# A change to a kernel

A Trainium2 kernel in raw Bass. Each change is traced through the code before it is run; then its result is given, and at the end why.

## The kernel

This version passes the check below. Parts that the changes do not touch are left out, as marked.

~~~python
from contextlib import ExitStack
import numpy as np
import concourse.bass as bass
from concourse import mybir
FP32 = mybir.dt.float32
FP32R = mybir.dt.float32r
BF16 = mybir.dt.bfloat16
I32 = mybir.dt.int32
ALU = mybir.AluOpType
ACT = mybir.ActivationFunctionType
AX = mybir.AxisListType
def xattn_program(nc, x, ctx, mask, Wq, bq, Wk, bk, Wv, bv, Wo, bo, ln_g, ln_b, out):
    B, S, D = x.shape
    SK = ctx.shape[1]
    H = 16
    DK = D // H
    P = 128
    C = D // P
    HG = H // C
    GK = HG * SK
    T = 4
    ROWS = T * P
    NB = B * S // ROWS
    NT = NB * T
    BB = S // ROWS
    MT = S // P
    HA = 4
    HV = H - HA
    RING = 3
    SCALE = float(np.sqrt(np.float32(DK)))
    NEG = -1e9 * SCALE
    LN_EPS = 1e-5
    SUM_EPS = 1e-9
    STEPS = NB + 3
    LOOP_FROM, LOOP_TO = 3, 3 + (NB - 3) // BB * BB
    x_rows = x.rearrange("b s d -> (b s) d").rearrange("(n p) d -> n p d", p=P)
    out_rows = out.rearrange("b s d -> (b s) d").rearrange("(n p) d -> n p d", p=P)
    es = ExitStack()
    with es:
        def sb(name, shape, dt):
            return es.enter_context(nc.sbuf_tensor(name, shape, dt))
        def sem(name):
            return es.enter_context(nc.semaphore(name))
        ident = sb("ident", [P, P], FP32)
        minus_half = sb("minus_half", [P, 1], FP32)
        ln_eps = sb("ln_eps", [P, 1], FP32)
        WqT_hi = sb("WqT_hi", [P, C, D], FP32R)
        WqT_lo = sb("WqT_lo", [P, C, D], FP32R)
        WoT_hi = sb("WoT_hi", [P, C, D], FP32R)
        WoT_lo = sb("WoT_lo", [P, C, D], FP32R)
        K_hi = sb("K_hi", [P, C, B, SK], FP32R)
        K_lo = sb("K_lo", [P, C, B, SK], FP32R)
        Kd_hi = sb("Kd_hi", [P, C, HG, SK], FP32R)
        Kd_lo = sb("Kd_lo", [P, C, HG, SK], FP32R)
        V_all = sb("V_all", [SK, B, D], FP32)
        V_now = sb("V_now", [SK, D], FP32)
        mask_f = sb("mask_f", [P, MT, SK], FP32)
        mask_bias = sb("mask_bias", [P, MT, SK], BF16)
        qk_bias = sb("qk_bias", [P, 2 * C], FP32)
        bo_row = sb("bo_row", [P, D], FP32)
        g_row = sb("g_row", [P, D], FP32)
        b_row = sb("b_row", [P, D], FP32)
        with nc.sbuf_tensor("WvT_lo", [P, RING, C, D], FP32R) as under_x_bo, \
                nc.sbuf_tensor("WvT_hi", [P, C, D], FP32R) as under_Y:
            WvT_lo, WvT_hi = under_x_bo[:, RING - 1, :, :], under_Y[:, :, :]
        x_bo = sb("x_bo", [P, RING, T, D], FP32)
        Y = sb("Y", [P, T, D], FP32)
        x_in = sb("x_in", [P, T, D], FP32)
        xT_hi = AT_hi = sb("xT_AT_hi", [P, C, ROWS], FP32R)
        xT_lo = AT_lo = sb("xT_AT_lo", [P, C, ROWS], FP32R)
        QT_hi = sb("QT_hi", [P, 2, C, ROWS], FP32R)
        QT_lo = sb("QT_lo", [P, 2, C, ROWS], FP32R)
        E = sb("E", [P, T, H, SK], FP32)
        PT = sb("PT", [P, H, ROWS], FP32)
        rowmax = sb("rowmax", [P, T, H], FP32)
        exp_bias = sb("exp_bias", [P, T, HA], FP32)
        rowsum = sb("rowsum", [P, T, H], FP32)
        rowsum_eps = sb("rowsum_eps", [P, T, H], FP32)
        inv_sum = sb("inv_sum", [P, T, H], FP32)
        bn = sb("bn", [P, T, 6], FP32)
        mean_var = sb("mean_var", [P, T, 2], FP32)
        var_eps = sb("var_eps", [P, T], FP32)
        rstd = sb("rstd", [P, T], FP32)
        W_nat = {n: PT[:, C * i:C * i + C, :] for i, n in enumerate("kvqo")}
        flat = E[:, :, :, :].rearrange("p t h k -> p (t h k)")
        ctx_nat = flat[0:SK, 0:B * D].rearrange("p (b d) -> p b d", b=B)
        qk_nat = flat[0:2 * C, B * D:B * D + P]
        bv_row = V_now[:, :]
        VT = PT[:, 0:C, 0:B * SK]
        ctxT_hi, ctxT_lo = (w[:, :, :].rearrange("p c d -> p (c d)")[:, 0:C * B * SK]
                            .rearrange("p (c n) -> p c n", c=C) for w in (WoT_hi, WoT_lo))
        W_hi = {"q": WqT_hi, "o": WoT_hi, "k": QT_hi[:, 1, :, :],
                "v": WvT_hi}
        W_lo = {"q": WqT_lo, "o": WoT_lo, "k": QT_lo[:, 1, :, :],
                "v": WvT_lo}
        mask_i = Y[:, :, :].rearrange("p t d -> p (t d)")[:, 0:MT * SK].bitcast(I32) \
            .rearrange("p (t k) -> p t k", t=MT)
        banks = [es.enter_context(nc.psum_tensor(f"bank{i}", [P, 4, 512], FP32)) if i == 0 else
                 es.enter_context(nc.psum_tensor(f"bank{i}", [P, 512], FP32)) for i in (0, 4, 5, 6, 7)]
        scores_ps, pt_ps_bank, *turn_banks = banks
        def prep_bank(n):
            if n >= EARLY:
                k = n - EARLY
                return turn_banks[0][:, :] if k < LATE_IN_TURN and k % 2 else pt_ps_bank[:, :]
            return scores_ps[:, n % 5, :] if n % 5 < 4 else pt_ps_bank[:, :]
        def pt_depth(s):
            return 4 if isinstance(s, int) and s == NB + 1 else 1
        def pt_bank(s, g):
            return scores_ps[:, g, :] if pt_depth(s) == 4 else pt_ps_bank[:, :]
        def out_bank(i):
            return turn_banks[i % 3][:, :]
        def xt_bank(i):
            return turn_banks[(T + i) % 3][:, :]
        def q_bank(g):
            return turn_banks[(2 * T + g) % 3][:, :]
        def av_bank(g):
            return turn_banks[(3 * T + g) % 3]
        w_loaded = {n: [sem(f"w{n}_loaded{i}") for i in range(C)] for n in "kvqo"}
        ctx_loaded = sem("ctx_loaded")
        qk_loaded = sem("qk_loaded")
        bv_loaded = sem("bv_loaded")
        bo_loaded = sem("bo_loaded")
        rows_loaded = sem("rows_loaded")
        mask_loaded = sem("mask_loaded")
        ident_zeroed = sem("ident_zeroed")
        ident_ready = sem("ident_ready")
        Kd_zeroed = sem("Kd_zeroed")
        prep_ps = sem("prep_ps")
        prep_act = sem("prep_act")
        prep_dve = sem("prep_dve")
        mask_ready = sem("mask_ready")
        x_loaded = [sem(f"x_loaded{i}") for i in range(T)]
        xt_ps = sem("xt_ps")
        xt_hi = sem("xt_hi")
        xt_lo = sem("xt_lo")
        x_bo_ready = sem("x_bo_ready")
        q_ps = sem("q_ps")
        q_hi = sem("q_hi")
        q_ready = sem("q_ready")
        kd_ready = sem("kd_ready")
        s_ps = sem("s_ps")
        biased = sem("biased")
        max_ready = sem("max_ready")
        exp_bias_ready = sem("exp_bias_ready")
        shifted = sem("shifted")
        exp_ready = sem("exp_ready")
        weighted = sem("weighted")
        sum_ready = sem("sum_ready")
        sum_eps_ready = sem("sum_eps_ready")
        inv_ready = sem("inv_ready")
        probs_ready = sem("probs_ready")
        pt_ps = sem("pt_ps")
        pt_ready = sem("pt_ready")
        v_ready = sem("v_ready")
        av_ps = sem("av_ps")
        at_hi = sem("at_hi")
        at_lo = sem("at_lo")
        out_ps = sem("out_ps")
        y_ready = sem("y_ready")
        bn_ready = sem("bn_ready")
        aggr_turn = sem("aggr_turn")
        stats_ready = sem("stats_ready")
        centered = sem("centered")
        var_eps_ready = sem("var_eps_ready")
        rstd_ready = sem("rstd_ready")
        scaled = sem("scaled")
        normed = sem("normed")
        finished = sem("finished")
        stored = [sem(f"stored{i}") for i in range(T)]
        block = es.enter_context(nc.Block())
        PREP = ([("bias", None, 0)] + [("wT", "q", i) for i in range(C)] + [("ctxT", None, c) for c in range(C)] +
                [("wT", "k", i) for i in range(C)] + [("K", None, g) for g in range(C)])
        EARLY = len(PREP)
        PREP += ([("wT", "v", i) for i in range(C)] + [("VT", None, g) for g in range(C)] +
                 [("V", None, b) for b in range(B)] +
                 [("wT", "o", i) for i in range(C)])
        LATE_IN_TURN = 2 * C
        FILLS_BEHIND = (2, 0, 0, 3, 4, 4, 4, 0)
        assert sum(FILLS_BEHIND) == EARLY and BB == 4
        def fills_behind(unit):
            at = sum(FILLS_BEHIND[:unit])
            return range(at, at + FILLS_BEHIND[unit])
        def readers(use):
            return {"bias": ("dve",), "V": ("dve",), "VT": ("act",)}.get(use[0], ("act", "dve"))
        def prep_count(engine, n):
            return sum(engine in readers(u) for u in PREP[:n])
        def dve_count(kind, w, c):
            return prep_count("dve", PREP.index((kind, w, c)) + 1)
        def valid(tile):
            return not isinstance(tile, int) or 0 <= tile < NT
        def has(b):
            return not isinstance(b, int) or 0 <= b < NB
        def is_last(s, i):
            return isinstance(s, int) and s == STEPS - 1 and i == T - 1
        def steps(engine, step):
            for s in range(1, LOOP_FROM):
                step(s, s % BB)
            with engine.Fori(0, (LOOP_TO - LOOP_FROM) // BB) as i:
                for k in range(LOOP_FROM, LOOP_FROM + BB):
                    step(BB * i + k, k % BB)
            for s in range(LOOP_TO, STEPS):
                step(s, s % BB)
        @block.sync
        def _(sp):
            def load_w(n, w, i):
                sp.dma_start(W_nat[n][:, i, :], w[i * P:i * P + P, :]).then_inc(w_loaded[n][i], 16)
            def load_x(i):
                sp.dma_start(x_in[:, i, :], x_rows[i]).then_inc(x_loaded[i], 16)
            def load_row(n, row, vector):
                sp.dma_start(row, vector.rearrange("(a n) -> a n", a=1).broadcast_to((row.shape[0], D))) \
                    .then_inc(n, 16)
            load_x(0), load_w("q", Wq, 0), load_x(1), load_x(2), load_x(3)
            for i in range(1, C):
                load_w("q", Wq, i)
            sp.dma_start(ctx_nat, ctx.rearrange("b k d -> k b d")).then_inc(ctx_loaded, 16)
            for i in range(C):
                load_w("k", Wk, i)
            load_row(bo_loaded, bo_row[:, :], bo)
            sp.dma_start(mask_i, mask.rearrange("a b (t p) k -> p (a b t) k", p=P)).then_inc(mask_loaded, 16)
            for i in range(C):
                load_w("v", Wv, i)
            load_row(bv_loaded, bv_row, bv)
            for i in range(C):
                load_w("o", Wo, i)
            load_row(rows_loaded, g_row[:, :], ln_g)
            load_row(rows_loaded, b_row[:, :], ln_b)
            def step(s, phase):
                b_out = s - 3
                b_next = s + 1
                def store(i):
                    if has(b_out):
                        if is_last(s, i):
                            sp.wait_ge(finished, 1)
                        else:
                            sp.wait_ge(normed, 4 * b_out + i + 1)
                        sp.dma_start(out_rows[bass.ds(4 * b_out + i, 1)].rearrange("a p d -> p (a d)"),
                                     Y[:, i, :]).then_inc(stored[i], 16)
                def load(i):
                    if has(s) and has(b_next):
                        sp.wait_ge(xt_ps, 4 * s + i + 1)
                        sp.wait_ge(x_bo_ready, 4 * s + i + 1)
                        sp.dma_start(x_in[:, i, :],
                                     x_rows[bass.ds(4 * b_next + i, 1)].rearrange("a p d -> p (a d)")) \
                            .then_inc(x_loaded[i], 16)
                load(0), load(1), load(2), store(0), store(1), load(3), store(2), store(3)
            step(0, 0)
            steps(sp, step)
            for i in range(T):
                sp.wait_ge(stored[i], 16 + 16 * NB)
        @block.tensor
        def _(pe):
            mm = nc.tensor.matmul
            def accumulate(bank, products):
                for n, (a, b) in enumerate(products):
                    last = mm(bank, a, b, start=(n == 0), stop=(n == len(products) - 1))
                return last
            def fill(n):
                kind, w, c = PREP[n]
                bank = prep_bank(n)
                k = n - EARLY
                if k < 0:
                    before = n - 5
                elif k < LATE_IN_TURN:
                    before = n - 2 if k >= 2 else EARLY - 1
                else:
                    before = n - 2 if k == LATE_IN_TURN else n - 1
                if k == 1:
                    pe.wait_ge(q_ready, 2)
                if before >= 0 and PREP[before][0] == "VT":
                    pe.wait_ge(prep_act, prep_count("act", before + 1))
                elif before >= 0:
                    pe.wait_ge(prep_dve, prep_count("dve", before + 1))
                if kind == "bias":
                    pe.wait_ge(qk_loaded, 32)
                    last = nc.tensor.transpose(bank[:, 0:2 * C], qk_nat, ident[0:2 * C, 0:2 * C])
                elif kind == "wT":
                    pe.wait_ge(w_loaded[w][c], 16)
                    for k in range(C):
                        last = nc.tensor.transpose(bank[:, k * P:k * P + P], W_nat[w][:, c, k * P:k * P + P],
                                                   ident[:, :])
                elif kind == "ctxT":
                    if c == 0:
                        pe.wait_ge(ctx_loaded, 16)
                    for b in range(B):
                        last = nc.tensor.transpose(bank[:, b * SK:b * SK + SK],
                                                   ctx_nat[:, b, c * P:c * P + P], ident[0:SK, 0:SK])
                elif kind == "K":
                    pe.wait_ge(prep_dve, max(dve_count("ctxT", None, C - 1), dve_count("wT", "k", c)))
                    products = [(W_hi["k"][:, k, c * P:c * P + P], ctxT_lo[:, k, :]) for k in range(C)]
                    products += [(W_lo["k"][:, k, c * P:c * P + P], ctxT_hi[:, k, :]) for k in range(C)]
                    products += [(W_hi["k"][:, k, c * P:c * P + P], ctxT_hi[:, k, :]) for k in range(C)]
                    last = accumulate(bank[:, 0:B * SK], products)
                elif kind == "VT":
                    pe.wait_ge(prep_dve, dve_count("wT", "v", c))
                    products = [(W_hi["v"][:, k, c * P:c * P + P], ctxT_lo[:, k, :]) for k in range(C)]
                    products += [(W_lo["v"][:, k, c * P:c * P + P], ctxT_hi[:, k, :]) for k in range(C)]
                    products += [(W_hi["v"][:, k, c * P:c * P + P], ctxT_hi[:, k, :]) for k in range(C)]
                    last = accumulate(bank[:, 0:B * SK], products)
                else:
                    pe.wait_ge(prep_act, prep_count("act", PREP.index(("VT", None, C - 1)) + 1))
                    for g in range(C):
                        last = nc.tensor.transpose(bank[0:SK, g * P:g * P + P], VT[:, g, c * SK:c * SK + SK],
                                                   ident[:, :])
                last.then_inc(prep_ps, 1)
            def step(s, phase):
                bx, bs, ba, bo_ = s, s - 1, s - 2, s - 3
                def XT(i):
                    if not has(bx):
                        return
                    pe.wait_ge(x_loaded[i], 16 * bx + 16)
                    if i < 3 and has(bo_):
                        pe.wait_ge(y_ready, 4 * bo_ + i + 2)
                    elif i < 3 and bx:
                        pe.wait_ge(q_ready, 4 * bx)
                    if isinstance(bx, int) and bx == 1 and i == 2:
                        pe.wait_ge(prep_act, prep_count("act", EARLY + LATE_IN_TURN))
                    if i == 3:
                        pe.wait_ge(xt_lo, 4 * bx + 1)
                    for k in range(C):
                        last = nc.tensor.transpose(xt_bank(i)[:, k * P:k * P + P], x_in[:, i, k * P:k * P + P],
                                                   ident[:, :])
                    last.then_inc(xt_ps, 1)
                def Q(g):
                    if not has(bx):
                        return
                    if g == 0:
                        pe.wait_ge(xt_lo, 4 * bx + 4)
                    if g == 3:
                        pe.wait_ge(q_ready, 4 * bx + 1)
                    if isinstance(bx, int) and bx == 0:
                        pe.wait_ge(prep_dve, dve_count("wT", "q", g))
                    last = accumulate(q_bank(g), [(w[:, k, g * P:g * P + P], r[:, k, :])
                                                  for w, r in ((WqT_lo, xT_hi), (WqT_hi, xT_lo), (WqT_hi, xT_hi))
                                                  for k in range(C)])
                    last.then_inc(q_ps, 1)
                def S(t, half):
                    if not has(bs):
                        return
                    tile = 4 * bs + t
                    if t == 0 and half == 0:
                        pe.wait_ge(q_ready, 4 * bs + 4)
                    if not isinstance(tile, int) or tile:
                        pe.wait_ge(biased, 2 * tile - 1 + half)
                    if t == 0 and phase == 1:
                        pe.wait_ge(kd_ready, 2 * (bs // BB) + half + 1)
                    for g in (2 * half, 2 * half + 1):
                        last = accumulate(scores_ps[:, g, 0:GK],
                                          [(q[:, (phase - 1) % 2, g, t * P:t * P + P],
                                            kd[:, g, :, :].rearrange("p j k -> p (j k)"))
                                           for q, kd in ((QT_lo, Kd_hi), (QT_hi, Kd_lo), (QT_hi, Kd_hi))])
                    last.then_inc(s_ps, 1)
                def PTr(t, g):
                    tile = 4 * bs + t - 3
                    if not valid(tile):
                        return
                    if g == 0:
                        pe.wait_ge(probs_ready, tile + 1)
                        if isinstance(tile, int) and tile == 0:
                            pe.wait_ge(prep_dve, prep_count("dve", len(PREP)))
                    if pt_depth(s) == 1 and (not isinstance(tile, int) or tile or g):
                        pe.wait_ge(pt_ready, 4 * tile + g)
                    elif pt_depth(s) == 4:
                        if t == 0:
                            pe.wait_ge(biased, 2 * NT)
                        else:
                            pe.wait_ge(pt_ready, 4 * tile + g - 3)
                    for j in range(HG):
                        last = nc.tensor.transpose(pt_bank(s, g)[0:SK, j * P:j * P + P],
                                                   E[:, (t + 1) % 4, HG * g + j, :], ident[:, :])
                    last.then_inc(pt_ps, 1)
                def AV(g):
                    if not has(ba):
                        return
                    if g == 0:
                        pe.wait_ge(pt_ready, 16 * ba + 16)
                        if phase == 2:
                            pe.wait_ge(v_ready, ba // BB + 1)
                    if g == 3:
                        pe.wait_ge(at_lo, 4 * ba + 1)
                    elif has(bx):
                        pe.wait_ge(q_ready, 4 * bx + g + 2)
                    elif has(bo_):
                        pe.wait_ge(y_ready, 4 * bo_ + (4, 2, 3)[g])
                    for j in range(HG):
                        h = HG * g + j
                        last = mm(av_bank(g)[DK * j:DK * j + DK, :], V_now[:, DK * h:DK * h + DK],
                                  PT[0:SK, h, :], start=True, stop=True, tile_position=(0, DK * j))
                    last.then_inc(av_ps, 1)
                def OUT(i):
                    if not has(bo_):
                        return
                    if i == 0:
                        pe.wait_ge(at_lo, 4 * bo_ + 4)
                    if i == 3:
                        pe.wait_ge(y_ready, 4 * bo_ + 1)
                    last = accumulate(out_bank(i), [(a[:, k, i * P:i * P + P], w[:, k, :])
                                                    for a, w in ((AT_hi, WoT_lo), (AT_lo, WoT_hi), (AT_hi, WoT_hi))
                                                    for k in range(C)])
                    last.then_inc(out_ps, 1)
                def late(n):
                    fill(EARLY + n)
                if isinstance(s, int) and s == 0:
                    for unit in range(2 * T):
                        XT(unit) if unit < T else Q(unit - T)
                        for n in fills_behind(unit):
                            fill(n)
                    pe.wait_ge(prep_dve, prep_count("dve", EARLY))
                    return
                if isinstance(s, int) and s == 1:
                    late(0), late(1), S(0, 0), late(2), S(0, 1), late(3), XT(0), S(1, 0), late(4), S(1, 1)
                    late(5), late(6), late(7), S(2, 0), late(8), XT(1), XT(2), late(9), XT(3), late(10)
                    S(2, 1), late(11), S(3, 0), late(12), Q(0), late(13), Q(1), late(14), Q(2), late(15), Q(3)
                    PTr(3, 0), S(3, 1), PTr(3, 1), PTr(3, 2), PTr(3, 3)
                    return
                if isinstance(s, int) and s == 2:
                    XT(0), S(0, 0), PTr(0, 0), XT(1), S(0, 1), PTr(0, 1), XT(2), XT(3), PTr(0, 2), S(1, 0)
                    S(1, 1), PTr(0, 3), Q(0), PTr(1, 0), Q(1), PTr(1, 1), S(2, 0), PTr(1, 2), S(2, 1)
                    PTr(1, 3), Q(2), PTr(2, 0), PTr(2, 1), S(3, 0), PTr(2, 2), S(3, 1), PTr(2, 3), Q(3), AV(0)
                    PTr(3, 0), AV(1), PTr(3, 1), AV(2), PTr(3, 2), AV(3), PTr(3, 3)
                    return
                if isinstance(s, int) and s == NB:
                    S(0, 0), PTr(0, 0), S(0, 1), PTr(0, 1), OUT(0), PTr(0, 2), S(1, 0), PTr(0, 3), OUT(1)
                    PTr(1, 0), S(1, 1), PTr(1, 1), OUT(2), PTr(1, 2), S(2, 0), PTr(1, 3), OUT(3), PTr(2, 0)
                    S(2, 1), PTr(2, 1), S(3, 0), PTr(2, 2), S(3, 1), PTr(2, 3), AV(0), PTr(3, 0), AV(1)
                    PTr(3, 1), AV(2), PTr(3, 2), AV(3), PTr(3, 3)
                    return
                if isinstance(s, int) and s == NB + 1:
                    PTr(0, 0), PTr(0, 1), PTr(0, 2), PTr(0, 3), OUT(0), OUT(1), OUT(2), OUT(3), PTr(1, 0)
                    PTr(1, 1), PTr(1, 2), PTr(1, 3), PTr(2, 0), PTr(2, 1), PTr(2, 2), PTr(2, 3), AV(0), AV(1)
                    AV(2), AV(3)
                    return
                if isinstance(s, int) and s == NB + 2:
                    OUT(0), OUT(1), OUT(2), OUT(3)
                    return
                S(0, 0), S(0, 1), PTr(0, 0), OUT(0), PTr(0, 1), S(1, 0), S(1, 1), PTr(0, 2), OUT(1), PTr(0, 3)
                OUT(2), PTr(1, 0), OUT(3), PTr(1, 1), XT(0), XT(1), PTr(1, 2), XT(2), S(2, 0), PTr(1, 3)
                XT(3), S(2, 1), S(3, 0), PTr(2, 0), Q(0), PTr(2, 1), Q(1), PTr(2, 2), Q(2), S(3, 1), PTr(2, 3)
                Q(3), AV(0), PTr(3, 0), AV(1), PTr(3, 1), AV(2), PTr(3, 2), AV(3), PTr(3, 3)
            pe.wait_ge(ident_ready, 1)
            step(0, 0)
            steps(pe, step)
        @block.scalar
        def _(act):
            cp = nc.scalar.activation
            act.dma_start(qk_nat[0:C, :], bq.rearrange("(g p) -> g p", p=P)).then_inc(qk_loaded, 16)
            act.dma_start(qk_nat[C:2 * C, :], bk.rearrange("(g p) -> g p", p=P)).then_inc(qk_loaded, 16)
            act.wait_ge(ident_zeroed, 3)
            cp(rstd[:, 0:1], minus_half[:, :], ACT.Exp)
            def fill_out(n):
                kind, w, c = PREP[n]
                if "act" not in readers(PREP[n]):
                    return
                bank = prep_bank(n)
                act.wait_ge(prep_ps, n + 1)
                if (kind, w, c) == ("wT", "v", 0):
                    act.wait_ge(mask_ready, 2)
                if kind == "K":
                    last = cp(K_hi[:, c, :, :].rearrange("p b k -> p (b k)"), bank[:, 0:B * SK],
                              ACT.Identity, bias=qk_bias[:, C + c:C + c + 1])
                elif kind == "VT":
                    last = cp(VT[:, c, :], bank[:, 0:B * SK], ACT.Copy)
                elif kind == "ctxT":
                    last = cp(ctxT_hi[:, c, :], bank[:, 0:B * SK], ACT.Copy)
                else:
                    last = cp(W_hi[w][:, :, c * P:c * P + P], bank.rearrange("p (k r) -> p k r", k=C), ACT.Copy)
                last.then_inc(prep_act, 1)
            def step(s, phase):
                bx, bs, ba, bo_ = s, s - 1, s - 2, s - 3
                def XT_hi(i):
                    if not has(bx):
                        return
                    act.wait_ge(xt_ps, 4 * bx + i + 1)
                    cp(xT_hi[:, :, i * P:i * P + P], xt_bank(i).rearrange("p (k r) -> p k r", k=C),
                       ACT.Copy).then_inc(xt_hi, 1)
                def Q_hi(g):
                    if not has(bx):
                        return
                    act.wait_ge(q_ps, 4 * bx + g + 1)
                    cp(QT_hi[:, phase % 2, g, :], q_bank(g), ACT.Identity, bias=qk_bias[:, g:g + 1]).then_inc(q_hi, 1)
                def K_copy(half):
                    if phase != 0 or not has(s):
                        return
                    if isinstance(s, int) and s == 0:
                        act.wait_ge(prep_dve, dve_count("K", None, 2 * half + 1))
                    else:
                        act.wait_ge(s_ps, 8 * s - 1 + half)
                    groups = slice(2 * half, 2 * half + 2)
                    for src, dst in ((K_hi, Kd_hi), (K_lo, Kd_lo)):
                        for j in range(HG):
                            rows = slice(DK * j, DK * j + DK)
                            last = cp(dst[rows, groups, j, :],
                                      src[rows, groups, bass.ds(s // BB, 1), :]
                                      .rearrange("p g b k -> p g (b k)").bitcast(FP32), ACT.Copy)
                    last.then_inc(kd_ready, 1)
                def exponent(t):
                    tile = 4 * bs + t - 1
                    if not valid(tile):
                        return
                    act.wait_ge(shifted, tile + 1)
                    act.wait_ge(exp_bias_ready, tile + 1)
                    i = (t + 3) % 4
                    for h in range(HV, H):
                        cp(E[:, i, h, :], E[:, i, h, :], ACT.Exp, scale=1.0 / SCALE,
                           bias=exp_bias[:, i, h - HV:h - HV + 1])
                    e = E[:, i, 0:HV, :]
                    cp(e, e, ACT.Exp, scale=1.0 / SCALE).then_inc(exp_ready, 1)
                def PT_out(t, g):
                    tile = 4 * bs + t - 3
                    if not valid(tile):
                        return
                    act.wait_ge(pt_ps, 4 * tile + g + 1)
                    i = (t + 1) % 4
                    cp(PT[0:SK, HG * g:HG * g + HG, i * P:i * P + P],
                       pt_bank(s, g)[0:SK, :].rearrange("p (j r) -> p j r", j=HG), ACT.Copy).then_inc(pt_ready, 1)
                def V_copy():
                    if phase != 2 or not has(ba):
                        return
                    if isinstance(ba, int) and ba == 0:
                        act.wait_ge(prep_dve, dve_count("V", None, B - 1))
                    else:
                        act.wait_ge(av_ps, 4 * ba)
                    cp(V_now[:, :], V_all[:, bass.ds(ba // BB, 1), :].rearrange("p b d -> p (b d)"),
                       ACT.Copy).then_inc(v_ready, 1)
                def AV_hi(g):
                    if not has(ba):
                        return
                    act.wait_ge(av_ps, 4 * ba + g + 1)
                    cp(AT_hi[:, g, :], av_bank(g)[:, :], ACT.Copy).then_inc(at_hi, 1)
                def LN_scale(i):
                    if not has(bo_):
                        return
                    act.wait_ge(centered, 4 * bo_ + i + 1)
                    act.wait_ge(rstd_ready, 4 * bo_ + i + 1)
                    cp(Y[:, i, :], Y[:, i, :], ACT.Copy, scale=rstd[:, i:i + 1]).then_inc(scaled, 1)
                def late_hi(n):
                    fill_out(EARLY + n)
                if isinstance(s, int) and s == 0:
                    act.wait_ge(Kd_zeroed, 2)
                    for unit in range(2 * T):
                        if unit == T:
                            act.wait_ge(prep_dve, 1)
                        XT_hi(unit) if unit < T else Q_hi(unit - T)
                        for n in fills_behind(unit):
                            fill_out(n)
                            if PREP[n] == ("K", None, 1):
                                K_copy(0)
                            if PREP[n] == ("K", None, 3):
                                K_copy(1)
                    return
                if isinstance(s, int) and s == 1:
                    late_hi(0), late_hi(1), late_hi(2), late_hi(3), XT_hi(0), late_hi(4), late_hi(5)
                    late_hi(6), late_hi(7), exponent(1), XT_hi(1), XT_hi(2), exponent(2), XT_hi(3)
                    late_hi(12), late_hi(13), Q_hi(0), Q_hi(1), late_hi(14), exponent(3), Q_hi(2), late_hi(15)
                    PT_out(3, 0), Q_hi(3), PT_out(3, 1), PT_out(3, 2), PT_out(3, 3)
                    return
                if isinstance(s, int) and s == 2:
                    XT_hi(0), PT_out(0, 0), XT_hi(1), PT_out(0, 1), XT_hi(2), XT_hi(3), PT_out(0, 2)
                    exponent(0), PT_out(0, 3), exponent(1), PT_out(1, 0), PT_out(1, 1), PT_out(1, 2)
                    exponent(2), PT_out(1, 3), Q_hi(0), Q_hi(1), PT_out(2, 0), Q_hi(2), PT_out(2, 1), V_copy()
                    PT_out(2, 2), PT_out(2, 3), exponent(3), Q_hi(3), PT_out(3, 0), AV_hi(0), AV_hi(1)
                    PT_out(3, 1), PT_out(3, 2), AV_hi(2), AV_hi(3), PT_out(3, 3)
                    return
                if isinstance(s, int) and s == NB:
                    PT_out(0, 0), exponent(0), PT_out(0, 1), PT_out(0, 2), PT_out(0, 3), exponent(1)
                    PT_out(1, 0), PT_out(1, 1), PT_out(1, 2), PT_out(1, 3), exponent(2), PT_out(2, 0)
                    PT_out(2, 1), LN_scale(0), PT_out(2, 2), LN_scale(1), PT_out(2, 3), exponent(3)
                    PT_out(3, 0), AV_hi(0), PT_out(3, 1), AV_hi(1), PT_out(3, 2), AV_hi(2), AV_hi(3)
                    PT_out(3, 3), LN_scale(2), LN_scale(3)
                    return
                if isinstance(s, int) and s == NB + 1:
                    PT_out(0, 0), PT_out(0, 1), PT_out(0, 2), exponent(0), PT_out(0, 3), PT_out(1, 0)
                    PT_out(1, 1), PT_out(1, 2), PT_out(1, 3), PT_out(2, 0), PT_out(2, 1), PT_out(2, 2)
                    PT_out(2, 3), LN_scale(0), AV_hi(0), AV_hi(1), LN_scale(1), AV_hi(2), AV_hi(3)
# ... lines 574 to 587 left out
        def _(dve):
            tt = nc.vector.tensor_tensor
            for i in range(T):
                dve.sem_inc(stored[i], 16)
            for kd in (Kd_hi, Kd_lo):
                nc.vector.memset(kd[:, :, :, :].bitcast(FP32), 0.0).then_inc(Kd_zeroed, 1)
            def fill_out(n):
                kind, w, c = PREP[n]
# ... lines 596 to 611 left out
                elif kind == "V":
                    dve.wait_ge(bv_loaded, 16)
                    last = tt(V_all[:, c, :], bank[0:SK, :], bv_row, ALU.add)
                else:
                    dve.wait_ge(prep_act, prep_count("act", n + 1))
                    cols = slice(c * P, c * P + P)
                    last = tt(W_lo[w][:, :, cols], bank.rearrange("p (k r) -> p k r", k=C),
                              W_hi[w][:, :, cols].bitcast(FP32), ALU.subtract)
                last.then_inc(prep_dve, 1)
            def masks():
                dve.wait_ge(mask_loaded, 16)
                nc.vector.tensor_copy(mask_f[:, :, :], mask_i).then_inc(mask_ready, 1)
                dve.wait_ge(mask_ready, 1)
                nc.vector.tensor_scalar(mask_bias[:, :, :], mask_f[:, :, :], 0.0, NEG,
                                        ALU.is_equal, ALU.mult).then_inc(mask_ready, 1)
            def step(s, phase):
                bx, bs, ba, bo_ = s, s - 1, s - 2, s - 3
                def XT_lo(i):
                    if not has(bx):
                        return
                    dve.wait_ge(xt_hi, 4 * bx + i + 1)
                    cols = slice(i * P, i * P + P)
                    tt(xT_lo[:, :, cols], xt_bank(i).rearrange("p (k r) -> p k r", k=C),
                       xT_hi[:, :, cols].bitcast(FP32), ALU.subtract).then_inc(xt_lo, 1)
                def Q_lo(g):
                    if not has(bx):
                        return
                    dve.wait_ge(q_hi, 4 * bx + g + 1)
                    nc.vector.scalar_tensor_tensor(out=QT_lo[:, phase % 2, g, :], in0=q_bank(g),
                                                   scalar=qk_bias[:, g:g + 1],
                                                   in1=QT_hi[:, phase % 2, g, :].bitcast(FP32),
                                                   op0=ALU.add, op1=ALU.subtract).then_inc(q_ready, 1)
                def bias(t, half):
                    tile = 4 * bs + t
                    if not valid(tile):
                        return
                    dve.wait_ge(s_ps, 2 * tile + half + 1)
                    if half == 0 and (not isinstance(tile, int) or tile >= 4):
                        dve.wait_ge(pt_ps, 4 * tile - 12)
                    tt(E[:, t, 2 * HG * half:2 * HG * half + 2 * HG, :].rearrange("p (g j) k -> p g j k", g=2),
                       scores_ps[:, 2 * half:2 * half + 2, 0:GK].rearrange("p g (j k) -> p g j k", j=HG),
                       mask_bias[:, bass.ds(bs % BB * T + t, 1), :].unsqueeze(2).broadcast_to((P, 2, HG, SK)),
                       ALU.add).then_inc(biased, 1)
                def row_max(t):
                    tile = 4 * bs + t
                    if not valid(tile):
                        return
                    dve.wait_ge(biased, 2 * tile + 2)
                    nc.vector.tensor_reduce(out=rowmax[:, t, :], in_=E[:, t, :, :], op=ALU.max, axis=AX.X) \
                        .then_inc(max_ready, 1)
                def shift(t):
                    tile = 4 * bs + t
                    if not valid(tile):
                        return
                    dve.wait_ge(max_ready, tile + 1)
                    nc.vector.tensor_scalar(exp_bias[:, t, :], rowmax[:, t, HV:H], -1.0 / SCALE, None, ALU.mult) \
                        .then_inc(exp_bias_ready, 1)
                    e = E[:, t, 0:HV, :]
                    tt(e, e, rowmax[:, t, 0:HV].unsqueeze(2).broadcast_to((P, HV, SK)), ALU.subtract) \
                        .then_inc(shifted, 1)
                def row_sum(t):
                    tile = 4 * bs + t - 2
                    if not valid(tile):
                        return
                    i = (t + 2) % 4
                    dve.wait_ge(weighted, tile + 1)
                    nc.vector.tensor_reduce(out=rowsum[:, i, :], in_=E[:, i, :, :], op=ALU.add, axis=AX.X) \
                        .then_inc(sum_ready, 1)
                def sum_eps(t):
                    tile = 4 * bs + t - 2
                    if not valid(tile):
                        return
                    i = (t + 2) % 4
                    dve.wait_ge(sum_ready, tile + 1)
                    nc.vector.tensor_scalar(rowsum_eps[:, i, :], rowsum[:, i, :], SUM_EPS, None, ALU.add) \
                        .then_inc(sum_eps_ready, 1)
                def inverse(t):
                    tile = 4 * bs + t - 2
                    if not valid(tile):
                        return
                    i = (t + 2) % 4
                    dve.wait_ge(sum_eps_ready, tile + 1)
                    nc.vector.reciprocal(inv_sum[:, i, :], rowsum_eps[:, i, :]).then_inc(inv_ready, 1)
                def AV_lo(g):
                    if not has(ba):
                        return
                    dve.wait_ge(at_hi, 4 * ba + g + 1)
                    tt(AT_lo[:, g, :], av_bank(g)[:, :], AT_hi[:, g, :].bitcast(FP32), ALU.subtract) \
                        .then_inc(at_lo, 1)
                def residual(i):
                    if not has(bo_):
                        return
                    tile = 4 * bo_ + i
                    dve.wait_ge(out_ps, tile + 1)
                    dve.wait_ge(x_bo_ready, tile + 1)
                    dve.wait_ge(stored[i], 16 + 16 * bo_)
                    tt(Y[:, i, :], out_bank(i),
                       x_bo[:, bass.ds(bo_ % RING, 1), i, :].rearrange("p r d -> p (r d)"), ALU.add) \
                        .then_inc(y_ready, 1)
                def stats(i):
                    if not has(bo_):
                        return
                    dve.wait_ge(y_ready, 4 * bo_ + i + 1)
                    nc.vector.bn_stats(bn[:, i, :], Y[:, i, :]).then_inc(bn_ready, 1)
                def aggregate(i):
                    if not has(bo_):
                        return
                    dve.wait_ge(bn_ready, 4 * bo_ + i + 1)
                    dve.sem_inc(aggr_turn, 1)
                    nc.vector.bn_aggr(mean_var[:, i, :], bn[:, i, :]).then_inc(stats_ready, 1)
                def center(i):
                    if not has(bo_):
                        return
                    dve.wait_ge(stats_ready, 4 * bo_ + i + 1)
                    nc.vector.scalar_tensor_tensor(out=Y[:, i, :], in0=Y[:, i, :], scalar=mean_var[:, i, 0:1],
                                                   in1=g_row[:, :], op0=ALU.subtract, op1=ALU.mult) \
                        .then_inc(centered, 1)
                def finish(i):
                    tile = 4 * bo_ + i
                    dve.wait_ge(centered, tile + 1)
                    dve.wait_ge(rstd_ready, tile + 1)
                    nc.vector.scalar_tensor_tensor(out=Y[:, i, :], in0=Y[:, i, :], scalar=rstd[:, i:i + 1],
                                                   in1=b_row[:, :], op0=ALU.mult, op1=ALU.add) \
                        .then_inc(finished, 1)
                def late_lo(n):
                    fill_out(EARLY + n)
                if isinstance(s, int) and s == 0:
                    for unit in range(2 * T):
                        XT_lo(unit) if unit < T else Q_lo(unit - T)
                        if unit == 2 * T - 2:
                            masks()
# ... lines 743 to 793 left out
        def _(pool):
# ... lines 795 to 800 left out
            pool.wait_ge(bo_loaded, 16)
            def step(s, phase):
                bx, bs, bo_ = s, s - 1, s - 3
                def add_bo(i):
                    if not has(bx):
                        return
                    pool.wait_ge(x_loaded[i], 16 * bx + 16)
                    if not isinstance(bx, int) or bx >= RING:
                        pool.wait_ge(y_ready, 4 * (bx - RING) + i + 1)
                    nc.gpsimd.tensor_tensor(out=x_bo[:, bass.ds(bx % RING, 1), i, :].rearrange("p r d -> p (r d)"),
                                            in0=x_in[:, i, :], in1=bo_row[:, :], op=ALU.add) \
                        .then_inc(x_bo_ready, 1)
                def weigh(t):
                    tile = 4 * bs + t - 1
                    if not valid(tile):
                        return
                    pool.wait_ge(exp_ready, tile + 1)
                    e = E[:, (t + 3) % 4, :, :]
                    b_tile = (bs * T + t - 1) % MT
                    nc.gpsimd.tensor_tensor(out=e, in0=e, in1=mask_f[:, bass.ds(b_tile, 1), :]
                                            .broadcast_to((P, H, SK)), op=ALU.mult).then_inc(weighted, 1)
                def normalise(t):
                    tile = 4 * bs + t - 2
                    if not valid(tile):
                        return
                    i = (t + 2) % 4
                    pool.wait_ge(inv_ready, tile + 1)
                    e = E[:, i, :, :]
                    nc.gpsimd.tensor_tensor(out=e, in0=e, in1=inv_sum[:, i, :].unsqueeze(2)
                                            .broadcast_to((P, H, SK)), op=ALU.mult).then_inc(probs_ready, 1)
                def inv_std(i):
                    if not has(bo_):
                        return
                    tile = 4 * bo_ + i
                    pool.wait_ge(stats_ready, tile + 1)
                    nc.gpsimd.tensor_tensor(out=var_eps[:, i:i + 1], in0=mean_var[:, i, 1:2], in1=ln_eps[:, :],
                                            op=ALU.add).then_inc(var_eps_ready, 1)
                    pool.wait_ge(var_eps_ready, tile + 1)
                    nc.gpsimd.tensor_tensor(out=rstd[:, i:i + 1], in0=var_eps[:, i:i + 1],
                                            in1=minus_half[:, :], op=ALU.pow).then_inc(rstd_ready, 1)
                def add_beta(i):
                    if not has(bo_):
                        return
                    pool.wait_ge(scaled, 4 * bo_ + i + 1)
                    nc.gpsimd.tensor_tensor(out=Y[:, i, :], in0=Y[:, i, :], in1=b_row[:, :], op=ALU.add) \
                        .then_inc(normed, 1)
# ... lines 847 to 877 left out
_INPUTS = ["x", "ctx_1024", "mask_1x1xSxS2_if1", "L0_xattn_Wq", "L0_xattn_bq", "L0_xattn_Wk", "L0_xattn_bk",
           "L0_xattn_Wv", "L0_xattn_bv", "L0_xattn_Wo", "L0_xattn_bo", "L0_xattn_ln_g", "L0_xattn_ln_b"]
def kernel(**inputs):
    import concourse.bacc as bacc
    from concourse.bass_utils import run_bass_kernel_spmd
    nc = bacc.Bacc("TRN2", target_bir_lowering=False, num_devices=1, dynamic_dma_scratch_size=1024)
    arrays, args = {}, []
    for name in _INPUTS:
        a = np.ascontiguousarray(inputs[name])
        arrays[f"in_{name}"] = a
        args.append(nc.dram_tensor(f"in_{name}", a.shape, mybir.dt.from_np(a.dtype), kind="ExternalInput").ap())
    out = nc.dram_tensor("out_y", inputs["x"].shape, FP32, kind="ExternalOutput").ap()
# ... lines 890 to 893 left out
~~~

## The check

Each version is built for the chip and then run in the instruction-level simulator with its race detector on. The run must end, and the outputs must be finite and agree with the reference within bounds. A version can fail by a data race, a semaphore race, a deadlock, NaN or inf, wrong values, a read of memory that it has not written, or a refusal by the build. The simulator fills memory that was never written with NaN and refuses most reads of bytes that still belong to an earlier tile.

## Change 1, to the kernel above

~~~diff
--- before.py
+++ after.py
@@ -18,6 +18,9 @@
     C = D // P
     HG = H // C
     GK = HG * SK
+    HP = HG // 2
+    GP = HP * SK
+    PR = HP * DK
     T = 4
     ROWS = T * P
     NB = B * S // ROWS
@@ -50,8 +53,8 @@
         WoT_lo = sb("WoT_lo", [P, C, D], FP32R)
         K_hi = sb("K_hi", [P, C, B, SK], FP32R)
         K_lo = sb("K_lo", [P, C, B, SK], FP32R)
-        Kd_hi = sb("Kd_hi", [P, C, HG, SK], FP32R)
-        Kd_lo = sb("Kd_lo", [P, C, HG, SK], FP32R)
+        Kd_hi = sb("Kd_hi", [P, C, HP, SK], FP32R)
+        Kd_lo = sb("Kd_lo", [P, C, HP, SK], FP32R)
         V_all = sb("V_all", [SK, B, D], FP32)
         V_now = sb("V_now", [SK, D], FP32)
         mask_f = sb("mask_f", [P, MT, SK], FP32)
@@ -188,6 +191,9 @@
             return prep_count("dve", PREP.index((kind, w, c)) + 1)
         def valid(tile):
             return not isinstance(tile, int) or 0 <= tile < NT
+        def place(h):
+            g, p, e = h // HG, h % HG // HP, h % HP
+            return HG * (g // 2 * 2 + p) + HP * (g % 2) + e
         def has(b):
             return not isinstance(b, int) or 0 <= b < NB
         def is_last(s, i):
@@ -343,11 +349,15 @@
                         pe.wait_ge(biased, 2 * tile - 1 + half)
                     if t == 0 and phase == 1:
                         pe.wait_ge(kd_ready, 2 * (bs // BB) + half + 1)
-                    for g in (2 * half, 2 * half + 1):
-                        last = accumulate(scores_ps[:, g, 0:GK],
-                                          [(q[:, (phase - 1) % 2, g, t * P:t * P + P],
-                                            kd[:, g, :, :].rearrange("p j k -> p (j k)"))
-                                           for q, kd in ((QT_lo, Kd_hi), (QT_hi, Kd_lo), (QT_hi, Kd_hi))])
+                    for e in range(2):
+                        g = 2 * half + e
+                        for n, (q, kd) in enumerate(((QT_lo, Kd_hi), (QT_hi, Kd_lo), (QT_hi, Kd_hi))):
+                            for p in range(2):
+                                rows = slice(PR * p, PR * p + PR)
+                                last = mm(scores_ps[:, 2 * half + p, GP * e:GP * e + GP],
+                                          q[rows, (phase - 1) % 2, g, t * P:t * P + P],
+                                          kd[rows, g, :, :].rearrange("p j k -> p (j k)"),
+                                          start=(n == 0), stop=(n == 2), tile_position=(PR * p, 0))
                     last.then_inc(s_ps, 1)
                 def PTr(t, g):
                     tile = 4 * bs + t - 3
@@ -384,7 +394,7 @@
                     for j in range(HG):
                         h = HG * g + j
                         last = mm(av_bank(g)[DK * j:DK * j + DK, :], V_now[:, DK * h:DK * h + DK],
-                                  PT[0:SK, h, :], start=True, stop=True, tile_position=(0, DK * j))
+                                  PT[0:SK, place(h), :], start=True, stop=True, tile_position=(0, DK * j))
                     last.then_inc(av_ps, 1)
                 def OUT(i):
                     if not has(bo_):
@@ -488,7 +498,7 @@
                     for src, dst in ((K_hi, Kd_hi), (K_lo, Kd_lo)):
                         for j in range(HG):
                             rows = slice(DK * j, DK * j + DK)
-                            last = cp(dst[rows, groups, j, :],
+                            last = cp(dst[rows, groups, j % HP, :],
                                       src[rows, groups, bass.ds(s // BB, 1), :]
                                       .rearrange("p g b k -> p g (b k)").bitcast(FP32), ACT.Copy)
                     last.then_inc(kd_ready, 1)
~~~

### Trace

1. The hunks, in order.
 - Constants: `HP = HG // 2`, `GP = HP * SK`, `PR = HP * DK`.
 - `Kd_hi`, `Kd_lo`: third dimension goes from HG to HP.
 - New helper `place(h)`, which maps a head to a slot index.
 - `S`: three full-row matmuls per group become six half-row matmuls. They use `scores_ps` banks `2*half+p`, columns `GP*e`, and `tile_position=(PR*p, 0)`.
 - `AV`: the moving operand goes from `PT[0:SK, h, :]` to `PT[0:SK, place(h), :]`.
 - `K_copy`: the destination slot goes from `j` to `j % HP`.
 - No semaphore, count or wait changes.

2. Numbers. `W_nat` takes `PT[:, C*i:C*i+C, :]`, of width ROWS = 512, for four matrices of D columns. So D = 512, C = 4, HG = 4, DK = 32, HP = 2 and PR = 64. SK is not printed; GP is 2·SK, half of the old GK. SBUF use falls, so space is no question.

3. Does `Kd` hold the right blocks? `K_copy` writes rows 32j..32j+31 into slot j%2. Rows 0–31 go to slot 0, 32–63 to slot 1, 64–95 to slot 0, and 96–127 to slot 1. The rest stays zero from the `memset` over the whole tensor, which precedes the copies through `act.wait_ge(Kd_zeroed, 2)`. For p=0, rows 0–63 are block diagonal over heads 4g and 4g+1. For p=1, rows 64–127 are block diagonal over 4g+2 and 4g+3. All of it is written before `kd_ready`, and `S` waits on that at phase 1.

4. Are the half-row matmuls legal? Both operands start at partition 0 or 64, matching row positions 0 and 64. M is 128 and the output starts at partition 0, as column 0 asks. The Trainium skill's matmul page wants the row position to match the operands' start partition, among 0/32/64/96. That holds. K is 64 and N is 2·SK, within one bank.

5. Do two row tiles meet in one bank? The bank is `2*half + p` and the row tile is p. With half=0, p=0 always writes bank 0 and p=1 always bank 1; with half=1 they write banks 2 and 3. The PSUM page says different row tiles may not write one bank at once, and here each bank sees one row tile from `S`. Neighbouring transposes use all 128 rows and go to other banks, or to these after waits on `biased`.

6. Do the start flags destroy partial sums? In bank 0, e=0 runs n=0,1,2 on columns 0..GP-1 and ends. Then e=1, n=0 has `start=True` and clears the bank's bits but not its data. The e=0 sum is complete by then, so its values stay. Only one group is open per bank at a time.

7. Does the last increment cover both row tiles? `last` is p=1, n=2, e=1. The tensor engine page states that matmuls start and complete in program order, so `s_ps` also covers p=0. `bias` and later `K_copy` waits on `s_ps` keep their meaning.

8. Is the head order consistent? `bias` copies bank 2·half+p, column slot 2e+r, to E slot 8·half+4p+2e+r. The head computed there is 4(2·half+e)+2p+r. `place` gives 4(g//2·2+p)+2(g%2)+r with g=2·half+e, which is the same number. Max, exponent, mask, sum and scaling work per slot, and `PTr`/`PT_out` keep slots. Values therefore agree if PT is intact when `AV` reads it.

9. Slots read by `AV`:
 - AV(0): heads 0,1,2,3 read slots 0,1,4,5.
 - AV(1): heads 4,5,6,7 read slots 2,3,6,7.
 - AV(2): heads 8–11 read slots 8,9,12,13.
 - AV(3): heads 12–15 read slots 10,11,14,15.
 Earlier, AV(g) read exactly slots 4g..4g+3.

10. Is every slot written before its read? AV(0) waits `pt_ready, 16 * ba + 16`, which covers all sixteen slots over four tiles of block ba. Later AVs follow on the same queue. The read-after-write side closes.

11. Is every slot read before it is overwritten? PT is a single buffer. At t=3, `PTr`/`PT_out` handle tile `4*bs + 0`, the first tile of the next block. `PT_out(3, g)` writes `PT[0:SK, HG*g:HG*g+HG, i*P:i*P+P]` with i = (3+1)%4 = 0, columns 0–127 of slots 4g..4g+3. The only wait is `act.wait_ge(pt_ps, 4 * tile + g + 1)`.

12. At s=2 the PE order is `AV(0) PTr(3, 0), AV(1), PTr(3, 1), AV(2), PTr(3, 2), AV(3), PTr(3, 3)`. Here ba=0, bs=1 and tile=4. `PT_out(3, 0)` waits pt_ps ≥ 17, which PTr(3,0) raises. That transpose is behind AV(0) and ahead of AV(1). ACT may then write slots 0–3, columns 0–127, of block 1. AV(1) reads slots 2 and 3, all 512 columns, for heads 4 and 5 of block 0. Nothing makes `PT_out(3, 0)` wait for AV(1).

13. Could a wait order them the other way or indirectly? AV(1) waits `q_ready, 4*bx+g+2` = 11. That is raised by DVE `Q_lo`, fed by `Q_hi(2)`, which ACT issues before `PT_out(3, 0)`. So no order with `PT_out(3, 0)` results. ACT's list at s=2 is `PT_out(3, 0), AV_hi(0), AV_hi(1), PT_out(3, 1)`: the `AV_hi(1)` wait on `av_ps` comes after the write. The pair is unordered.

14. Other slots. AV(2) reads 8, 9, 12 and 13; PTr(3,0) and PTr(3,1) free 0–7 only, so no clash. AV(3) reads slots 10 and 11, while `PT_out(3, 2)` writes 8–11 after PTr(3,2), which is ahead of AV(3). At s=2 ACT runs `PT_out(3, 1), PT_out(3, 2), AV_hi(2)`, again with no wait for AV(3). AV(0)'s slots 4 and 5 are read before any of these writes. The middle step and s=NB share the same PE order, so the hazard recurs there. At s=NB+1 there is no PTr(3,·), so it does not.

15. Weighing. Layout, bank use, flags and head mapping hold. The fault is a write-after-read hazard on PT: slots 2,3 against AV(1), and slots 10,11 against AV(3), first met at s=2. The missing order is present on every schedule; mixed values would depend on timing, so the race is the earlier report. Left-out parts of `fill_out`, `kernel` and `step` cannot add a wait between the printed lines of `PT_out` and `AV`. The forecast is a data race between ACT's PT write and TensorE's PT read.

Verdict before the run: it fails with a data race (chance of passing: 4 in 100).

### Result

The version failed with a data race.

~~~text
RaceCondition: Single-core race (core 0)
WRITE(PT) without proper synchronization with prior op READ(PT) which is PE instruction #650, but this WRITE is only synchronized with PE instructions through #649.
Prior Instruction I-1247 :  PE Matmult wait:S[q_ready]>=11 out=[dt.float32@bank6_set:[[512, 32], [1, 512]]] in=[dt.float32@PT_set+1024:[[8192, 77], [1, 512]], dt.float32@V_now_set+128:[[512, 77], [1, 32]]] start_tensor_calc=True stop_tensor_calc=True tile_size=(128, 32) tile_position=(0, 0) 
Current Instruction I-3949 : ACT Activation wait:S[pt_ps]>=17 out=[dt.float32@PT_set:[[8192, 77], [512, 4], [1, 128]]] in=[dt.float32@bank4_set:[[512, 77], [1, 512]], 0, 1, 0] func=ActivationFunctionType.Copy  update:S[pt_ready]++1
~~~

## Trying a fix

Step 12 found this. PE #650 is the first `AV(1)` matmul: `V_now_set+128` is head 4, `PT_set+1024` is slot 2, `q_ready` 11. ACT I-3949 is `PT_out(3, 0)`, synchronised only through #649. Applying `place` in `PTr` removes both overlaps without new waits.

~~~diff
--- before.py
+++ after.py
@@ -377,5 +377,5 @@
                     for j in range(HG):
                         last = nc.tensor.transpose(pt_bank(s, g)[0:SK, j * P:j * P + P],
-                                                   E[:, (t + 1) % 4, HG * g + j, :], ident[:, :])
+                                                   E[:, (t + 1) % 4, place(HG * g + j), :], ident[:, :])
                     last.then_inc(pt_ps, 1)
                 def AV(g):
@@ -395,5 +395,5 @@
                         h = HG * g + j
                         last = mm(av_bank(g)[DK * j:DK * j + DK, :], V_now[:, DK * h:DK * h + DK],
-                                  PT[0:SK, place(h), :], start=True, stop=True, tile_position=(0, DK * j))
+                                  PT[0:SK, h, :], start=True, stop=True, tile_position=(0, DK * j))
                     last.then_inc(av_ps, 1)
                 def OUT(i):
~~~

`PT` returns to head order, so `AV(g)` reads only slots 4g to 4g+3, which `PTr(3, g)` follows on the queue. `PTr` now reads `E` across halves, but `probs_ready` covers the whole tile and `bias` waits for all four transposes through `pt_ps`, `4 * tile - 12`. No count, wait or space changes. The remaining risk is a fault in the half-row matmuls or their values that the race hid; the head map checks out. Chance of passing: 93 in 100.

The patched version passed the check.

The pass confirms the cure: neither the reported pair nor a race on slots 10 and 11 appears. The patched version was not run on a chip. It keeps the half-row score matmuls and half-size `Kd`, adds no wait, and gives up only the change's permuted read in `AV`. By the code, the edit in `AV` is the one that removes the overlaps; the edit in `PTr` puts the heads in the order that `AV` then expects. The two were run only together. The try's words that `PTr` now reads `E` across halves are wrong: `place` moves a head only within the eight slots of its own half, so PTr(t, 0) reads E slots 0, 1, 4 and 5, and PTr(t, 2) reads 8, 9, 12 and 13. The argument from `probs_ready` and `pt_ps` holds all the same. The printed code shows no further place to mend.

## Why change 1 failed

The rule comes from the code: PT is single-buffered, so `PT_out(3, g)` may write slots 4g to 4g+3 only once the AV matmuls that read them have finished. Its `pt_ps` wait proves only that the PE queue has got past `PTr(3, g)`.

Before the change that was enough: `AV(g)` read `PT[0:SK, h, :]` with `h = HG * g + j`, the very slots released by the `PTr(3, g)` behind it. The `pt_ps` wait protected PT only through that match of slots with queue order.

A chip is exposed too: the Trainium skill's architecture overview says that engines run in parallel and synchronize only through semaphores. What values it would return is not run.

The trace in hindsight. Step 12 decided it, and step 9's slot table and step 13's count of 11 recount correctly.

Step 5 is partly false: "Neighbouring transposes use all 128 rows and go to other banks, or to these after waits on `biased`". The step-0 fills also use `scores_ps` through `prep_bank`, and what precedes S there is `pe.wait_ge(prep_dve, prep_count("dve", EARLY))`. The ctxT transposes take SK rows, 77 by the message. Its conclusion stands.

Step 14's second pair, AV(3) on slots 10 and 11 against `PT_out(3, 2)`, is unreported because the run stopped at the first. The patched version lacks it: AV(3) reads slots 12 to 15. Step 14's claim that the hazard recurs in the middle step rests on the PE order alone; the ACT order of that step is in left-out lines. At s=NB both orders are printed and the claim holds. The pass supports steps 3, 4, 6 and 7, step 5's conclusion and step 8's head map in the simulator. `place` is still used, now on the E slots that `PTr` reads, so the permutation ends before PT.

To carry over. When a change permutes which slots of a single-buffered tile an instruction reads, recheck each slot against the overwriting engine's wait. A refill interleaved with the reads is safe only if every read of a slot is ordered before the write that refills it. Where the refill's only wait is on a later instruction of the readers' queue, as here, every read of the slot must precede that instruction; otherwise the refill needs a wait that covers the read itself.
